# Skipping TensorE work for expert tiles that hold no tokens, with a per-tile live flag and conditional transposes, up-projections and down-projections

A Trainium2 kernel in raw Bass, reviewed for correctness before it was run.

## The reference

~~~python
import numpy as np
import jax
import jax.numpy as jnp
def _softmax(x, axis=-1):
    return jax.nn.softmax(x, axis=axis)
def _gelu(x):
    return jax.nn.gelu(x, approximate=True)
def _silu(x):
    return jax.nn.silu(x)
def _sigmoid(x):
    return jax.nn.sigmoid(x)
def _layernorm(x, axis=-1, eps=1e-05):
    m = jnp.mean(x, axis=axis, keepdims=True)
    v = jnp.var(x, axis=axis, keepdims=True)
    return (x - m) / jnp.sqrt(v + eps)
def _scatter_add(tgt, idx, src, axis=0):
    return tgt.at[idx].add(src)
def _segment_sum(src, seg, n):
    return jax.ops.segment_sum(src, seg, n)
kernel_name = 'mk_recurrent_d1_jaxref_r4_32292f'
def setup_inputs(seed: int=0):
    np.random.seed(seed)
    _w = jnp.asarray
    def _L0_attn_setup():
        import jax, jax.numpy as jnp
        import numpy as np
        B_, L_, D_RES, D_INNER, N_STATE, K_CONV = (2, 256, 256, 128, 64, 3)
        def _causal_dwconv(x, w, b):
            xt = jnp.transpose(x, (0, 2, 1))
            k = w.shape[-1]
            out = jax.lax.conv_general_dilated(xt, w, (1,), [(k - 1, 0)], feature_group_count=w.shape[0])
            return jnp.transpose(out, (0, 2, 1)) + b
        def _s6(u, W_delta, b_delta, W_B, W_C, A_log, D):
            A = -jnp.exp(A_log)
            delta = jax.nn.softplus(u @ W_delta + b_delta)
            Bm = u @ W_B
            Cm = u @ W_C
            def step(h, inputs):
                u_t, d_t, b_t, c_t = inputs
                dA = jnp.exp(d_t[..., None] * A)
                h = dA * h + (d_t * u_t)[..., None] * b_t[:, None, :]
                y = jnp.einsum('bdn,bn->bd', h, c_t)
                return (h, y)
            h0 = jnp.zeros((u.shape[0], A.shape[0], A.shape[1]), u.dtype)
            xs = (jnp.swapaxes(u, 0, 1), jnp.swapaxes(delta, 0, 1), jnp.swapaxes(Bm, 0, 1), jnp.swapaxes(Cm, 0, 1))
            _, ys = jax.lax.scan(step, h0, xs)
            return jnp.swapaxes(ys, 0, 1) + u * D
        key = jax.random.key(seed)
        ks = jax.random.split(key, 8)
        s = lambda k, shp, sc: jax.random.normal(k, shp, dtype=jnp.float32) * sc
        return {'x': s(ks[0], (B_, L_, D_RES), 1.0), 'ln_gamma': jnp.ones((D_RES,), jnp.float32), 'ln_beta': jnp.zeros((D_RES,), jnp.float32), 'W_up': s(ks[1], (D_RES, 2 * D_INNER), 0.02), 'b_up': jnp.zeros((2 * D_INNER,), jnp.float32), 'conv_w': s(ks[2], (D_INNER, 1, K_CONV), 0.2), 'conv_b': jnp.zeros((D_INNER,), jnp.float32), 'W_delta': s(ks[3], (D_INNER, D_INNER), 0.02), 'b_delta': jnp.full((D_INNER,), -4.0, jnp.float32), 'W_B': s(ks[4], (D_INNER, N_STATE), 0.02), 'W_C': s(ks[5], (D_INNER, N_STATE), 0.02), 'A_log': jnp.log(jnp.broadcast_to(jnp.arange(1, N_STATE + 1, dtype=jnp.float32), (D_INNER, N_STATE))).copy(), 'D': jnp.ones((D_INNER,), jnp.float32), 'W_down': s(ks[6], (D_INNER, D_RES), 0.02), 'b_down': jnp.zeros((D_RES,), jnp.float32)}
    _L0_attn_in = _L0_attn_setup()
    def _L0_ffn_setup():
        import jax, jax.numpy as jnp
        import numpy as np
        W_SCALE = 0.02
        TOP_K = 2
        key = jax.random.key(seed)
        ks = jax.random.split(key, 5)
        B, S, H, I, E = (2, 256, 256, 1024, 8)
        return {'x': jax.random.normal(ks[0], (B, S, H), dtype=jnp.float32), 'gate': jax.random.normal(ks[1], (H, E), dtype=jnp.float32) * W_SCALE, 'experts_w1': jax.random.normal(ks[2], (E, H, I), dtype=jnp.float32) * W_SCALE, 'experts_w2': jax.random.normal(ks[3], (E, I, H), dtype=jnp.float32) * W_SCALE, 'experts_w3': jax.random.normal(ks[4], (E, H, I), dtype=jnp.float32) * W_SCALE}
    _L0_ffn_in = _L0_ffn_setup()
    _d = {'L0_attn_x': _L0_attn_in['x'], 'L0_attn_ln_gamma': _L0_attn_in['ln_gamma'], 'L0_attn_ln_beta': _L0_attn_in['ln_beta'], 'L0_attn_W_up': _L0_attn_in['W_up'], 'L0_attn_b_up': _L0_attn_in['b_up'], 'L0_attn_conv_w': _L0_attn_in['conv_w'], 'L0_attn_conv_b': _L0_attn_in['conv_b'], 'L0_attn_W_delta': _L0_attn_in['W_delta'], 'L0_attn_b_delta': _L0_attn_in['b_delta'], 'L0_attn_W_B': _L0_attn_in['W_B'], 'L0_attn_W_C': _L0_attn_in['W_C'], 'L0_attn_A_log': _L0_attn_in['A_log'], 'L0_attn_D': _L0_attn_in['D'], 'L0_attn_W_down': _L0_attn_in['W_down'], 'L0_attn_b_down': _L0_attn_in['b_down'], 'L0_ffn_gate': _L0_ffn_in['gate'], 'L0_ffn_experts_w1': _L0_ffn_in['experts_w1'], 'L0_ffn_experts_w2': _L0_ffn_in['experts_w2'], 'L0_ffn_experts_w3': _L0_ffn_in['experts_w3']}
    _x0 = _d['L0_attn_x']
    _d['L0_attn_x'] = jax.random.normal(jax.random.fold_in(jax.random.key(seed), 1), (1, 4096, 256), dtype=_x0.dtype)
    del _x0
    return _d
def reference(L0_attn_x, L0_attn_ln_gamma, L0_attn_ln_beta, L0_attn_W_up, L0_attn_b_up, L0_attn_conv_w, L0_attn_conv_b, L0_attn_W_delta, L0_attn_b_delta, L0_attn_W_B, L0_attn_W_C, L0_attn_A_log, L0_attn_D, L0_attn_W_down, L0_attn_b_down, L0_ffn_gate, L0_ffn_experts_w1, L0_ffn_experts_w2, L0_ffn_experts_w3):
    def _L0_attn_ref(x, ln_gamma, ln_beta, W_up, b_up, conv_w, conv_b, W_delta, b_delta, W_B, W_C, A_log, D, W_down, b_down):
        import jax, jax.numpy as jnp
        import numpy as np
        B_, L_, D_RES, D_INNER, N_STATE, K_CONV = (2, 256, 256, 128, 64, 3)
        def _causal_dwconv(x, w, b):
            xt = jnp.transpose(x, (0, 2, 1))
            k = w.shape[-1]
            out = jax.lax.conv_general_dilated(xt, w, (1,), [(k - 1, 0)], feature_group_count=w.shape[0])
            return jnp.transpose(out, (0, 2, 1)) + b
        def _s6(u, W_delta, b_delta, W_B, W_C, A_log, D):
            A = -jnp.exp(A_log)
            delta = jax.nn.softplus(u @ W_delta + b_delta)
            Bm = u @ W_B
            Cm = u @ W_C
            def step(h, inputs):
                u_t, d_t, b_t, c_t = inputs
                dA = jnp.exp(d_t[..., None] * A)
                h = dA * h + (d_t * u_t)[..., None] * b_t[:, None, :]
                y = jnp.einsum('bdn,bn->bd', h, c_t)
                return (h, y)
            h0 = jnp.zeros((u.shape[0], A.shape[0], A.shape[1]), u.dtype)
            xs = (jnp.swapaxes(u, 0, 1), jnp.swapaxes(delta, 0, 1), jnp.swapaxes(Bm, 0, 1), jnp.swapaxes(Cm, 0, 1))
            _, ys = jax.lax.scan(step, h0, xs)
            return jnp.swapaxes(ys, 0, 1) + u * D
        mu = jnp.mean(x, -1, keepdims=True)
        var = jnp.mean((x - mu) ** 2, -1, keepdims=True)
        y = (x - mu) * jax.lax.rsqrt(var + 1e-05) * ln_gamma + ln_beta
        up = y @ W_up + b_up
        left, right = jnp.split(up, 2, axis=-1)
        left = jax.nn.silu(_causal_dwconv(left, conv_w, conv_b))
        left = _s6(left, W_delta, b_delta, W_B, W_C, A_log, D)
        gated = left * jax.nn.silu(right)
        return x + gated @ W_down + b_down
    def _L0_ffn_ref(x, gate, experts_w1, experts_w2, experts_w3):
        import jax, jax.numpy as jnp
        import numpy as np
        W_SCALE = 0.02
        TOP_K = 2
        E = experts_w1.shape[0]
        router_logits = jnp.einsum('bsh,he->bse', x, gate)
        routing_weights, selected = jax.lax.top_k(router_logits, TOP_K)
        routing_weights = jax.nn.softmax(routing_weights, axis=-1)
        onehot = jax.nn.one_hot(selected, E, dtype=x.dtype)
        tok_w = jnp.einsum('bsk,bske->bse', routing_weights, onehot)
        g = jnp.einsum('bsh,ehi->ebsi', x, experts_w1)
        u = jnp.einsum('bsh,ehi->ebsi', x, experts_w3)
        hid = jax.nn.silu(g) * u
        eo = jnp.einsum('ebsi,eih->ebsh', hid, experts_w2)
        out = jnp.einsum('ebsh,bse->bsh', eo, tok_w)
        return out
    x = L0_attn_x
    xn = _layernorm(x, axis=-1)
    s = _L0_attn_ref(xn, L0_attn_ln_gamma, L0_attn_ln_beta, L0_attn_W_up, L0_attn_b_up, L0_attn_conv_w, L0_attn_conv_b, L0_attn_W_delta, L0_attn_b_delta, L0_attn_W_B, L0_attn_W_C, L0_attn_A_log, L0_attn_D, L0_attn_W_down, L0_attn_b_down)
    g = _silu(_L0_ffn_ref(xn, L0_ffn_gate, L0_ffn_experts_w1, L0_ffn_experts_w2, L0_ffn_experts_w3))
    x = x + s * g
    return x
_drawn_inputs = setup_inputs
def setup_inputs(seed=0):
    import zlib
    import numpy as np
    out = dict(_drawn_inputs(seed))
    spreads = {'L0_attn_ln_gamma': (1.0, 0.2),
     'L0_attn_ln_beta': (0.0, 0.1),
     'L0_attn_b_up': (0.0, 0.1),
     'L0_attn_conv_b': (0.0, 0.1),
     'L0_attn_b_delta': (-4.0, 0.2),
     'L0_attn_D': (1.0, 0.2),
     'L0_attn_b_down': (0.0, 0.1)}
    factors = {}
    for name, (base, spread) in spreads.items():
        noise = np.random.default_rng([zlib.crc32(name.encode()), seed]).standard_normal(out[name].shape)
        drawn = base * np.exp(spread * noise) if base else spread * noise
        out[name] = jnp.asarray(drawn.astype(out[name].dtype))
    for name, factor in factors.items():
        out[name] = (out[name] * factor).astype(out[name].dtype)
    return out
~~~

## The kernel before

This version passed the check below.

Parts that the change does not touch are left out, as marked.

~~~python
from contextlib import ExitStack
import numpy as np
import concourse.bass as bass
from concourse import mybir
P = 128
T, D, E, I, N = 4096, 256, 8, 1024, 64
NT = T // P
CH = 512
NC = T // CH
TC = CH // P
PAIRS = P // 2
QUADS = PAIRS // 4
SLOT = 256
SH = SLOT // P
TILES = 2 * T // SLOT + E
KS = I // P
WROW = 2 * 2 * P + D
ROW = D + 2
BODY = 2
BODIES = NC // BODY
AHEAD = BODY
LATE = AHEAD
ITS = BODY * PAIRS
BT = TILES // BODIES
PADS = 2 * SH
TR = 4
H_RING, P_RING, A_RING, B_RING = 8, 8, 4, 2
YH_RING = 6
EPS = 1e-5
F32, F32R, I32, U32 = mybir.dt.float32, mybir.dt.float32r, mybir.dt.int32, mybir.dt.uint32
ALU, ACT, AX = mybir.AluOpType, mybir.ActivationFunctionType, mybir.AxisListType
ds = bass.ds
assert TILES % BODIES == 0 and BT % 2 == 0
def body_turns():
    turns = []
    for i in range(BT):
        for k in range(KS):
            if k == TR:
                turns.append(("rows", i + 1, 0))
            turns.append(("step", i, k))
    for j in range(BODY):
        for n, kind in enumerate(("delta", "b", "c")):
            turns.insert(HALF_TURNS * j + 14 + 3 * n, (kind, j, 0))
    return turns
HALF_TURNS = (BT * (KS + 1) + 3 * BODY) // BODY
TURNS = body_turns()
FIRST_SCAN = dict(conv=11, tanh=15, silu=16, log=20, clip=20, b=24, c=28, split=23, store=34)
def body_order():
    order, done, late = [], 0, None
    for s in range(ITS):
        order.append(("mult", s, 0))
        if late is not None:
            order.append(("gate", late, 0))
        order.append(("scan", s, 0))
        if late is not None:
            order.append(("hid", late, 0))
        late = None
        if done < (s + 1) * len(TURNS) // ITS:
            order.append(("turn", done, 0))
            late = done if TURNS[done][0] == "step" else None
            done += 1
        for name, parts in (("conv", 3), ("silu", 3), ("clip", 1), ("log", 2), ("split", 9), ("store", 1)):
            at = s % PAIRS - FIRST_SCAN[name]
            if 0 <= at < parts:
                order.append((name, s // PAIRS, at))
    return order + [("gate", late, 0), ("hid", late, 0)]
def mamba_and_experts(nc, x, gam, bet, w_up, b_up, conv_w, conv_b, w_dl, b_dl, w_b2, w_c2, a_log,
                      dvec, w_dn, b_dn, gate, w_all, c_ident, c_upper, c_pick, c_win, c_first,
                      c_start, c_token, out):
    with ExitStack() as ctx:
        def sb(name, shape, dt=F32):
            return ctx.enter_context(nc.sbuf_tensor(name, shape, dt))
        def sem(name):
            return ctx.enter_context(nc.semaphore(name))
        x_sorted = nc.dram_tensor("x_sorted", [(TILES + 2) * SLOT, ROW], F32).ap()
        results = nc.dram_tensor("results", [2 * T + PADS * P, D], F32).ap()
        parts_d = nc.dram_tensor("parts_d", [4, P, T], F32).ap()
        tails_d = nc.dram_tensor("tails_d", [P, 2, T], F32).ap()
# ... lines 79 to 82 left out
        c_now = sb("c_now", [P, BODY, CH])
        wring = sb("wring", [P, KS, WROW])
        arena = sb("arena", [P, (H_RING + P_RING + A_RING + B_RING) * CH])
        stack = sb("stack", [P, 2, 4, CH], F32R)
        pick = sb("pick", [P, QUADS, P], F32R)
        tails = sb("tails", [P, 2, CH])
        carry = sb("carry", [P, PAIRS])
        a_neg = sb("a_neg", [P, PAIRS])
        xg = sb("xg", [P, SH, D])
        goal = sb("goal", [P, BT, SH, 2])
        xgT = sb("xgT", [P, 2, 2, SLOT])
        o_sb = sb("o_sb", [P, SH, D])
        th = sb("th", [P, 2, SLOT])
        gt = sb("gt", [P, SLOT])
        hid = sb("hid", [P, 4, SLOT])
        ident = sb("ident", [P, P])
        ones = sb("ones", [P, P])
        win = sb("win", [P, 62])
        first = sb("first", [P, E])
        start = sb("start", [P, TILES])
        token = sb("token", [P, NT])
        wdl = sb("wdl", [P, P])
        wbc = sb("wbc", [P, 2, P])
        wdn = sb("wdn", [P, D])
        gsb = sb("gsb", [P, 2, E])
        vec = sb("vec", [P, 12])
        half = sb("half", [P, 5])
        bdn = sb("bdn", [P, D])
        row_i = sb("row_i", [P, TILES], I32)
        new_i = sb("new_i", [P, TILES], I32)
        wup = hid[:, 0:2, :]
        upper, cpick = hid[:, 2, 0:P], hid[:, 2, P:P + 32]
        yh = wring[:, :, :].rearrange("p k c -> p (k c)").rearrange("p (n c) -> p n c", c=D)
        gated = tails[:, 0, :]
        colsT = (c_now, tails)
        ring = arena[:, :].rearrange("p (r t) -> p r t", t=CH)
        h_ring, p_ring = ring[:, 0:H_RING, :], ring[:, H_RING:H_RING + P_RING, :]
        a_ring = ring[:, H_RING + P_RING:H_RING + P_RING + A_RING, :]
        b_ring = ring[:, H_RING + P_RING + A_RING:, :]
        pad_rows = arena[:, 0:PADS * ROW].rearrange("p (v c) -> p v c", c=ROW)
        stat = ring[:, 14, 0:6 * NT].rearrange("p (n k) -> p n k", k=6)
        mv = ring[:, 14, 192:192 + 2 * NT].rearrange("p (n k) -> p n k", k=2)
        rs, ve, root = (ring[:, 14, 256 + NT * k:256 + NT * (k + 1)] for k in range(3))
        prob, slot_i, dest_i = (ring[:, 15, 2 * NT * k:2 * NT * (k + 1)].rearrange("p (k n) -> p k n", k=2) for k in range(3))
        slot_i, dest_i = slot_i.bitcast(U32), dest_i.bitcast(U32)
        def small(k, n=NT * E):
            return ring[:, 16 + k // 2, (k % 2) * 256:(k % 2) * 256 + n]
        def stage(k, name):
            at = dict(cv=0, dlt=0, hilo3=0, thl=1, ud=1, thr=2, sr=2, u=3, hilo2=3, ex=4, hilo0=4, ln=5, hilo1=5,
                      wm=6, du=6)[name]
            return spare[:, at, :] if k == LATE else ring[:, 7 * k + at, :]
        def of_chunk(rep, c, at):
            return rep[:, :, :].rearrange("p c t -> p (c t)")[:, ds(c * (CH + 2) + at, CH)]
        def rows_of(slot):
            return ring[:, slot:slot + 2, :].rearrange("p a t -> p (a t)").rearrange("p (n c) -> p n c", c=D)
        banks = [ctx.enter_context(nc.psum_tensor(f"bank{i}", [P, 512], F32)) for i in range(8)]
        dl_bank, du_bank, y_bank = banks[0:2], banks[2:4], banks[4]
        gu_bank, o_bank = banks[5:7], banks[7]
        u_banks = ((banks[0], banks[2], banks[3]), (banks[1], banks[2], banks[3]),
                   [gu_bank[TURNS.index((kind, 0, 0)) % 2] for kind in ("delta", "b", "c")])
        rows_bank = gu_bank[TURNS.index(("rows", BT, 0)) % 2]
        s_x = [sem(f"s_x{i}") for i in range(4)]
        s_cst, s_pad, s_ones, s_pre = (sem(k) for k in ("s_cst", "s_pad", "s_ones", "s_pre"))
# ... lines 146 to 155 left out
        s_dn, s_add, s_bias = (sem(k) for k in ("s_dn", "s_add", "s_bias"))
        s_w = [sem(f"s_w{i}") for i in range(KS)]
        s_xg, s_tr = sem("s_xg"), sem("s_tr")
        s_gu, s_xgT, s_th, s_gt, s_hid = (sem(k) for k in ("s_gu", "s_xgT", "s_th", "s_gt", "s_hid"))
        s_o, s_oev = sem("s_o"), sem("s_oev")
        s_res = sem("s_res")
        s_ld = [sem("s_ld0"), sem("s_ld1")]
        s_st = [sem("s_st0"), sem("s_st1")]
        s_f, s_tf, s_mix, s_fin = (sem(k) for k in ("s_f", "s_tf", "s_mix", "s_fin"))
        ORDER = body_order()
        CONSTS = 22
        KD = 7
        STORES = 16 * 6
        def ge(eng, s, b, per_body, n):
            if isinstance(b, int) and b * per_body + n <= 0:
                return
            eng.wait_ge(s, b * per_body + n)
        def bodies(eng, body):
            body(0, ORDER)
            with eng.Fori(1, BODIES - 1) as b:
                body(b, ORDER)
            body(BODIES - 1, [o for o in ORDER if o[0] not in FIRST_SCAN
                              and not (o[0] == "turn" and TURNS[o[1]][0] in ("delta", "b", "c"))])
        def begun(b):
            return not isinstance(b, int) or b > 0
        def coming(b, j):
            return b * BODY + AHEAD + j
        def in_pairs(eng, step):
            for c in range(2):
                step(c, c)
            with eng.Fori(1, NC // 2 - 1) as p:
                for k in range(2):
                    step(2 * p + k, k)
            for c in range(NC - 2, NC):
                step(c, c % 2)
        def after(eng, s, n):
            if not isinstance(n, int) or n > 0:
                eng.wait_ge(s, n)
        def half_of(c, k):
            return c // 2 if isinstance(c, int) else (c - k) // 2
        block = ctx.enter_context(nc.Block())
        @block.sync
        def _(sp):
            for q in range(4):
                sp.dma_start(xn[:, 8 * q:8 * q + 8, 0:D],
                             x[0, 1024 * q:1024 * q + 1024, :].rearrange("(n p) c -> p n c", p=P)).then_inc(s_x[q], 16)
            for dst, src in ((ident[:, :], c_ident), (upper, c_upper), (win[:, :], c_win),
                             (first[:, :], c_first), (start[:, :], c_start), (cpick, c_pick), (token[:, :], c_token),
                             (wup, w_up.rearrange("(h p) c -> p h c", p=P)), (wdl[:, :], w_dl),
# ... lines 205 to 211 left out
            for k in range(PADS):
                sp.dma_start(x_sorted.rearrange("(q v p) c -> v p q c", p=P, v=PADS)[k],
                             pad_rows[:, k, :].unsqueeze(1).broadcast_to([P, (TILES + 2) * SH // PADS, ROW])).then_inc(s_pre, 16)
            def store_parts(c, k):
                sp.wait_ge(s_dlt, (c + 1) * KD)
# ... lines 217 to 222 left out
            def load_stack(b, k):
                if isinstance(b, int) and b == 0:
                    sp.wait_ge(s_partd[k], STORES)
                else:
                    sp.wait_ge(s_partd[LATE], STORES * (BODY * (b - 1) + k + 1))
                for n in range(4):
# ... lines 229 to 231 left out
            def body(b, order):
                ge(sp, s_sel, b, ITS, -PAIRS)
                load_stack(b, 0)
                for kind, i, r in order:
                    if kind == "scan" and i == 8:
                        ge(sp, s_sel, b, ITS, 0)
                        load_stack(b, 1)
                    if kind == "scan" and i % PAIRS == 16:
                        k = i // PAIRS
                        ge(sp, s_add, b, 2 * BODY, 2 * k)
                        sp.dma_start(tails[:, :, :], tails_d[:, :, ds((b * BODY + k) * CH, CH)]).then_inc(s_tails, 16)
                    if kind == "store":
                        store_parts(coming(b, i), LATE)
                    if kind == "turn" and TURNS[i][0] == "step" and TURNS[i][2] == 0:
                        i = TURNS[i][1]
                        row = sp.value_load(row_i[0:1, ds(b * BT + i, 1)], min_val=0, max_val=(E - 1) * KS)
                        new = sp.value_load(new_i[0:1, ds(b * BT + i, 1)], min_val=0, max_val=1)
                        with sp.If(new > 0):
# ... lines 250 to 260 left out
            sp.wait_ge(s_partd[LATE], STORES * (NC - AHEAD))
            sp.wait_ge(s_res, 16 * SH * TILES)
            def load_rows(c, k):
                after(sp, s_fin, c - 1)
# ... lines 265 to 278 left out
        def _(pool):
            pool.wait_ge(s_slot, 1)
            pool.wait_ge(s_pre, 16 * PADS)
            for k in range(2):
# ... lines 283 to 287 left out
                for n in range(NT):
                    pool.indirect_dma_start(x_sorted, bass.IndirectOffsetOnAxis(slot_i[:, k, n:n + 1], 0),
                                            xn[:, n, :], None).then_inc(s_scat, 16)
            pool.wait_ge(s_bcev, 2 * AHEAD)
            pool.wait_ge(s_scat, 16 * 2 * NT)
            def scatter_results(i):
                for s in range(SH):
                    pool.indirect_dma_start(results, bass.IndirectOffsetOnAxis(goal[:, i % BT, s, 0:1].bitcast(U32), 0),
                                            o_sb[:, s, :], None).then_inc(s_res, 16)
            def body(b, order):
                due = None
# ... lines 299 to 319 left out
            bodies(pool, body)
            pool.wait_ge(s_oev, TILES)
            scatter_results(TILES - 1)
            def add_choices(c, k):
# ... lines 324 to 327 left out
        def _(act):
# ... lines 329 to 392 left out
            def load_rows(b, i):
# ... lines 394 to 398 left out
                act.dma_start(goal[:, i % BT, :, :], x_sorted[ds(first_row, SLOT), D:ROW].rearrange("(s p) c -> p s c", p=P)
                              ).then_inc(s_xg, 16)
            def evict_rows(b, i, bank):
                ge(act, s_tr, b, BT, i + 1)
                act.activation(xgT[:, i % 2, :, :].rearrange("p h t -> p (h t)"), bank[:, :], ACT.Copy).then_inc(s_xgT, 1)
            act.wait_ge(s_scat, 16 * 2 * NT)
            load_rows(0, 0)
# ... lines 406 to 418 left out
            def body(b, order):
                with_coming = not (isinstance(b, int) and b == BODIES - 1)
                for kind, i, r in order:
# ... lines 422 to 440 left out
                    elif kind == "turn":
                        turn, t, kk = TURNS[i]
                        if turn == "rows":
                            evict_rows(b, t, gu_bank[i % 2])
                            load_rows(b, t + 1)
                        elif turn == "delta":
                            softplus(coming(b, t), LATE, 0)
                        elif turn == "step":
                            k = KS * t + kk
                            ge(act, s_gu, b, BT * KS, k + 1)
                            ge(act, s_gt, b, BT * KS, k - 1)
                            act.activation(th[:, k % 2, :], gu_bank[i % 2][:, 0:SLOT], ACT.Tanh,
                                           scale=0.5).then_inc(s_th, 1)
                            if kk == 1 and (begun(b) or t > 0):
                                evict_out(b, t - 1)
            bodies(act, body)
# ... lines 457 to 462 left out
            in_pairs(act, tanh_mix)
            act.wait_ge(s_xg, 32 * (TILES + 2))
        @block.vector
        def _(v):
# ... lines 467 to 471 left out
            def inverse_deviation(k):
                stat_step(v.tensor_scalar(ve, mv[:, :, 1], EPS, None, ALU.add))
                v.wait_ge(s_root, k + 1)
                stat_step(v.reciprocal(rs, root))
# ... lines 476 to 479 left out
            def moments(waits):
                for n in range(NT):
                    if waits and n % 8 == 0:
                        v.wait_ge(s_x[n // 8], 16)
                    ins = v.bn_stats(stat[:, n, :], xn[:, n, 0:D])
# ... lines 485 to 487 left out
                stat_step(ins)
            moments(True)
            inverse_deviation(0)
            for n in range(NT):
                ins = v.tensor_scalar(xn[:, n, 0:D], xn[:, n, 0:D], mv[:, n, 0:1], rs[:, n:n + 1], ALU.subtract, ALU.mult)
                if n % TC == TC - 1 and n < NT - 1:
                    ins.then_inc(s_norm1, 1)
            stat_step(ins)
# ... lines 496 to 508 left out
            for k in range(PADS):
                ins = v.tensor_scalar(pad_rows[:, k, D:D + 1].bitcast(U32), token[:, 0:1], float(2 * T + k * P), None, ALU.add)
            ins.then_inc(s_pad, 1)
            v.memset(carry[:, :], 0.0)
            v.memset(c_rep[:, 0, 0:2], 0.0)
            v.tensor_scalar(half[:, 0:3], vec[:, 6:9], 0.5, None, ALU.mult)
            v.tensor_scalar(half[:, 3:4], vec[:, 9:10], 0.5, None, ALU.mult)
            v.tensor_scalar(half[:, 4:5], vec[:, 5:6], 0.5, None, ALU.mult).then_inc(s_setup, 1)
            n_rt = [0]
            def link(ins):
# ... lines 519 to 522 left out
            def ne(a):
                return a.rearrange("p (n e) -> p n e", e=E)
            def wide(a):
                return a.unsqueeze(2).broadcast_to([P, NT, E])
            lg, cand, hot1, hot2, msk = small(0), small(1), small(5), small(6), small(7)
            m1, m2, den = small(2, NT), ring[:, 17, 32:64], ring[:, 17, 64:96]
# ... lines 529 to 544 left out
            iv, xv, sv = (a.rearrange("p (e n) -> p e n", n=NT) for a in (incl, excl, slotf))
            cnt, pad, ends, shift, need = (ring[:, 17, 96 + 8 * k:104 + 8 * k] for k in range(5))
            v.wait_ge(s_cnt, 2)
            v.wait_ge(s_ones, 1)
            link(v.tensor_tensor_scan(out=incl, data0=small(11), data1=banks[7][:, 256:512], initial=0.0,
                                      op0=ALU.mult, op1=ALU.add))
            link(v.tensor_tensor(excl, incl, banks[7][:, 256:512], ALU.subtract))
            link(v.tensor_tensor(cnt, iv[:, :, NT - 1], xv[:, :, 0], ALU.subtract))
            te = ring[:, 16, 0:E * TILES].rearrange("p (e t) -> p e t", t=TILES)
            link(v.tensor_tensor(te, start[:, :].unsqueeze(1).broadcast_to([P, E, TILES]),
                                 cnt.unsqueeze(2).broadcast_to([P, E, TILES]), ALU.is_lt))
            link(v.tensor_reduce(need, te, AX.X, ALU.add))
            link(v.tensor_scalar(pad, need, float(SLOT), None, ALU.mult))
            link(v.tensor_tensor_scan(out=ends, data0=ones[:, 0:E], data1=pad, initial=0.0, op0=ALU.mult, op1=ALU.add))
            link(v.tensor_tensor(shift, ends, pad, ALU.subtract))
            link(v.tensor_tensor(shift, shift, xv[:, :, 0], ALU.subtract))
            link(v.tensor_tensor(slotf, excl, banks[7][:, 0:256], ALU.add))
            link(v.tensor_tensor(sv, sv, shift.unsqueeze(2).broadcast_to([P, E, NT]), ALU.add))
            for k, hot in enumerate((hot1, hot2)):
                link(v.tensor_tensor(ne(tmp), ne(hot), slotf.rearrange("p (e n) -> p n e", n=NT), ALU.mult))
                link(v.tensor_reduce(den, ne(tmp), AX.X, ALU.add))
                link(v.tensor_copy(slot_i[:, k, :], den))
            tl = ring[:, 16, 0:TILES * E].rearrange("p (t e) -> p t e", e=E)
            te2, new = ring[:, 16, 400:400 + TILES], ring[:, 16, 450:450 + TILES]
            link(v.tensor_tensor(tl, start[:, :].unsqueeze(2).broadcast_to([P, TILES, E]),
                                 ends.unsqueeze(1).broadcast_to([P, TILES, E]), ALU.is_ge))
            link(v.tensor_reduce(te2, tl, AX.X, ALU.add))
            link(v.tensor_scalar(te2, te2, float(E - 1), float(KS), ALU.min, ALU.mult))
            v.memset(new[:, 0:1], 1.0)
            link(v.tensor_tensor(new[:, 1:TILES], te2[:, 1:TILES], te2[:, 0:TILES - 1], ALU.not_equal))
            v.tensor_copy(row_i[:, :], te2)
            link(v.tensor_copy(new_i[:, :], new))
            v.wait_ge(s_rex2, 1)
            link(v.tensor_scalar(den, ratio, 1.0, None, ALU.add))
            link(v.reciprocal(den, den))
            link(v.tensor_scalar(prob[:, 0, :], den, 0.5, None, ALU.mult))
            v.tensor_tensor(prob[:, 1, :], prob[:, 0, :], ratio, ALU.mult)
            for k in range(2):
                v.tensor_scalar(dest_i[:, k, :], token[:, :], float(k * T), None, ALU.add)
            v.tensor_scalar(xn[:, :, D].bitcast(U32), token[:, :], 0.0, None, ALU.add)
            v.tensor_copy(xn[:, :, D + 1], prob[:, 0, :]).then_inc(s_slot, 1)
            v.wait_ge(s_slot, 1)
            def conv(c, k, tap):
                cv = stage(k, "cv")
                if tap == 0:
                    if k == LATE:
                        after(v, s_partd[LATE], STORES * (c - AHEAD))
                    v.wait_ge(s_lrev, c + 1)
                    v.tensor_scalar(cv, of_chunk(c_rep, c, 2), half[:, 2:3], half[:, 3:4], ALU.mult, ALU.add).then_inc(s_cvs, 1)
                else:
                    v.wait_ge(s_cvs, 2 * c + tap)
                    v.scalar_tensor_tensor(out=cv, in0=of_chunk(c_rep, c, 2 - tap), scalar=half[:, 2 - tap:3 - tap],
                                           in1=cv, op0=ALU.mult, op1=ALU.add).then_inc(s_cvs if tap == 1 else s_cv, 1)
            def silu(c, k, part):
                if part == 0:
# ... lines 600 to 602 left out
                elif part == 1:
                    v.scalar_tensor_tensor(out=stage(k, "sr"), in0=stage(k, "thr"), scalar=1.0, in1=b_rep[:, ds(c * CH, CH)],
                                           op0=ALU.add, op1=ALU.mult).then_inc(s_ud, 1)
                else:
                    v.wait_ge(s_u, c + 1)
                    v.wait_ge(s_ud, 2 * c + 1)
# ... lines 609 to 613 left out
            def split(c, k, part):
# ... lines 615 to 637 left out
                elif part == 7:
                    v.wait_ge(s_bc, 2 * c + 2)
                    v.tensor_copy(hilo[2], du).then_inc(s_dlt, 1)
                else:
                    v.wait_ge(s_dlt, base + 6)
                    v.tensor_tensor(hilo[3], du, hilo[2].bitcast(F32), ALU.subtract).then_inc(s_dlt, 1)
# ... lines 644 to 656 left out
            v.wait_ge(s_aneg, 1)
            v.tensor_scalar(a_neg[:, :], a_neg[:, :], -1.0, None, ALU.mult).then_inc(s_setup, 1)
            v.wait_ge(s_bcev, 2 * AHEAD)
            for k in range(AHEAD):
# ... lines 661 to 681 left out
            def body(b, order):
                for kind, i, r in order:
# ... lines 684 to 689 left out
                    elif kind == "scan":
                        s = i
                        if begun(b) or s > 0:
                            scan(b, s - 1)
                        if begun(b) or s >= PAIRS:
                            k = s // PAIRS - 1
                            if s % PAIRS == 5:
# ... lines 697 to 705 left out
                    elif kind == "split":
                        split(coming(b, i), LATE, r)
                    elif kind in ("gate", "hid"):
                        _, t, kk = TURNS[i]
                        k = KS * t + kk
                        if kind == "gate":
                            ge(v, s_th, b, BT * KS, k + 1)
                            ge(v, s_hid, b, BT * KS, k)
                            v.scalar_tensor_tensor(out=gt[:, :], in0=th[:, k % 2, :], scalar=1.0,
                                                   in1=gu_bank[i % 2][:, 0:SLOT], op0=ALU.add, op1=ALU.mult).then_inc(s_gt, 1)
                        else:
                            ge(v, s_gt, b, BT * KS, k + 1)
                            ge(v, s_o, b, BT * KS, k - 3)
                            v.tensor_tensor(hid[:, k % 4, :], gt[:, :], gu_bank[i % 2][:, SLOT:2 * SLOT],
                                            ALU.mult).then_inc(s_hid, 1)
            bodies(v, body)
# ... lines 722 to 738 left out
        def _(pe):
            pe.wait_ge(s_cst, 16 * CONSTS)
            def transpose_chunk(src, n0, c):
                for h in range(2):
                    for n in range(TC):
                        ins = pe.transpose(banks[2 * (c % 2) + h][:, n * P:(n + 1) * P], src[:, n0 + n, h * P:(h + 1) * P],
                                           ident[:, :])
                return ins
            def logits(c):
                pe.wait_ge(s_xev, c + 1)
# ... lines 749 to 753 left out
            for c in range(NC):
                if c < NC - 1:
                    pe.wait_ge(s_norm1, c + 1)
                else:
                    pe.wait_ge(s_stat, 9)
                after(pe, s_xev, c - 1)
# ... lines 760 to 771 left out
            def counts():
                pe.wait_ge(s_cnt, 1)
                pe.wait_ge(s_ones, 1)
                pe.matmul(banks[7][:, 0:256], upper, small(7), start=True, stop=True)
                pe.matmul(banks[7][:, 256:512], ones[:, :], small(7), start=True, stop=True).then_inc(s_cnt, 1)
            for c in range(NC):
                pe.wait_ge(s_norm2, c + 1)
                after(pe, s_yev, c - 1)
                if c < 2:
                    pe.wait_ge(s_xev, NC - 1 + c)
                transpose_chunk(yh, (c % YH_RING) * TC, c).then_inc(s_ytr, 1)
                if c > 0:
                    left_right(c - 1)
                if c == 3:
                    counts()
            left_right(NC - 1)
            def product(c, k, m):
                if m == 0:
                    pe.wait_ge(s_u, c + 1)
                w = wdl[:, :] if m == 0 else wbc[:, m - 1, :]
                pe.matmul(u_banks[k][m][:, :], w, stage(k, "u"), start=True, stop=True).then_inc(s_bc if m else s_dp, 1)
            pe.wait_ge(s_yev, NC)
            for c in range(AHEAD):
                for m in range(3):
                    if c and m == 1:
                        pe.wait_ge(s_bcev, 2)
                    product(c, c, m)
            pe.wait_ge(s_bcev, 2 * AHEAD)
            pe.wait_ge(s_dlt, KD * AHEAD)
            pe.wait_ge(s_lrev, NC)
            pe.wait_ge(s_setup, 3)
            def reduce_quad(b, q):
                i = q % QUADS
                ge(pe, s_hc, b, ITS, 4 * q + 4)
                if i == 0:
                    ge(pe, s_add, b, 2 * BODY, 2 * (q // QUADS))
                for g in range(4):
                    ins = pe.matmul(y_bank[32 * g:32 * g + 32, :], win[:, 30 - 2 * i:62 - 2 * i],
                                    p_ring[:, (4 * q + g) % P_RING, :], start=(i == 0), stop=(i == QUADS - 1),
                                    skip_group_check=True)
                ins.then_inc(s_red, 1)
            def down(b, k, h):
                ge(pe, s_gated, b, BODY, k + 1)
                if h:
                    ge(pe, s_add, b, 2 * BODY, 2 * k + 1)
                for n in range(2):
                    ins = pe.matmul(y_bank[:, n * D:(n + 1) * D], gated[:, (2 * h + n) * P:(2 * h + n + 1) * P], wdn[:, :],
                                    start=True, stop=True)
                ins.then_inc(s_dn, 1)
            def expert_out(b, k):
                i, r = k // KS, k % KS
                ge(pe, s_hid, b, BT * KS, k + 1)
                if r == 0:
                    ge(pe, s_oev, b, BT, i)
                for s in range(SH):
                    ins = pe.matmul(o_bank[:, s * D:(s + 1) * D], hid[:, k % 4, s * P:(s + 1) * P],
                                    wring[:, r, 4 * P:WROW], start=(r == 0 and s == 0), stop=(r == KS - 1),
                                    skip_group_check=True)
                ins.then_inc(s_o, 1)
            def transpose_rows(b, i, bank):
                ge(pe, s_xg, b, 32 * BT, 32 * (i + 1))
                for h in range(2):
                    for s in range(SH):
                        ins = pe.transpose(bank[:, h * SLOT + s * P:h * SLOT + (s + 1) * P],
                                           xg[:, s, h * P:(h + 1) * P], ident[:, :])
                ins.then_inc(s_tr, 1)
            def bank_free(b, n, last):
                n -= 2
                while last and n >= 0 and TURNS[n][0] in ("delta", "b", "c"):
                    n -= 2
                kind, t, k = TURNS[n]
                if n < 0:
                    t -= BT
                if kind == "step":
                    ge(pe, s_hid, b, BT * KS, KS * t + k + 1)
                elif kind == "rows":
                    ge(pe, s_xgT, b, BT, t + 1)
                elif kind == "delta":
                    pe.wait_ge(s_dlt, KD * coming(b, t) + 1)
                else:
                    pe.wait_ge(s_bcev, 2 * coming(b, t) + 1 + "bc".index(kind))
            def body(b, order):
                last = isinstance(b, int) and b == BODIES - 1
                for kind, i, _ in order:
                    if kind == "scan":
                        s = i
                        g, i16, par = s % 4, (s % PAIRS) // 4, s // PAIRS
                        if s % PAIRS == 0:
                            ge(pe, s_stack[par], b, 64, 64)
                        ge(pe, s_exp, b, ITS, s - 1)
                        ge(pe, s_bm, b, ITS, s - 1)
                        for rows, bank in ((slice(0, 64), dl_bank), (slice(64, P), du_bank)):
                            ins = pe.matmul(bank[s % 2][:, :], pick[rows, i16, :], stack[rows, par, g, :], start=True, stop=True)
                        ins.then_inc(s_sel, 1)
                        at = s % PAIRS
                        if at % 4 == 3 and at != 7 and (begun(b) or s > 3):
                            reduce_quad(b, s // 4 - 1)
                        if at in (6, 8) and (begun(b) or s > PAIRS):
                            down(b, s // PAIRS - 1, at // 2 - 3)
                        if at == 9:
                            reduce_quad(b, s // 4 - 2)
                    elif kind == "turn":
                        turn, t, kk = TURNS[i]
                        k = KS * t + kk
                        if turn == "step" and (begun(b) or k > 1):
                            expert_out(b, k - 2)
                        bank_free(b, i, last)
                        if turn == "rows":
                            transpose_rows(b, t, gu_bank[i % 2])
                        elif turn == "step":
                            if kk == 0:
                                ge(pe, s_xgT, b, BT, t + 1)
                            ge(pe, s_w[kk], b, 16 * BT, 16 * (t + 1))
                            for m in range(2):
                                for h in range(2):
                                    ins = pe.matmul(gu_bank[i % 2][:, m * SLOT:(m + 1) * SLOT],
                                                    wring[:, kk, (2 * m + h) * P:(2 * m + h + 1) * P],
                                                    xgT[:, t % 2, h, :], start=(h == 0), stop=(h == 1))
                            ins.then_inc(s_gu, 1)
                        else:
                            product(coming(b, t), LATE, ("delta", "b", "c").index(turn))
            transpose_rows(0, 0, rows_bank)
            bodies(pe, body)
            reduce_quad(BODIES, -1)
            expert_out(BODIES, -2)
            expert_out(BODIES, -1)
            down(BODIES, -1, 0)
            down(BODIES, -1, 1)
def kernel(**inputs):
    import concourse.bacc as bacc
    from concourse.bass_utils import run_bass_kernel_spmd as run
    a = {k: np.ascontiguousarray(v) for k, v in inputs.items()}
    at, ff = "L0_attn_", "L0_ffn_"
    def cols(v, n):
        return np.ascontiguousarray(v.reshape(n, P).T)
    pq = np.arange(P)
    w1 = a[ff + "experts_w1"].reshape(E, 2, P, KS, P).transpose(0, 3, 2, 1, 4)
    w3 = a[ff + "experts_w3"].reshape(E, 2, P, KS, P).transpose(0, 3, 2, 1, 4)
    arrays = dict(
        x=a[at + "x"], gam=cols(a[at + "ln_gamma"], 2), bet=cols(a[at + "ln_beta"], 2), w_up=a[at + "W_up"],
        b_up=cols(a[at + "b_up"], 2), conv_w=a[at + "conv_w"].reshape(P, 3), conv_b=a[at + "conv_b"].reshape(P, 1),
        w_dl=a[at + "W_delta"], b_dl=a[at + "b_delta"].reshape(P, 1),
        w_b2=np.concatenate([a[at + "W_B"]] * 2, 1), w_c2=np.concatenate([a[at + "W_C"]] * 2, 1),
        a_log=np.ascontiguousarray(a[at + "A_log"].reshape(4, QUADS, 2, N).transpose(2, 3, 1, 0).reshape(P, PAIRS)),
        dvec=a[at + "D"].reshape(P, 1), w_dn=a[at + "W_down"], b_dn=a[at + "b_down"], gate=a[ff + "gate"],
        w_all=np.concatenate([np.stack([w1, w3], 3).reshape(E * KS, P, 4 * P),
                              a[ff + "experts_w2"].reshape(E * KS, P, D)], 2),
        c_ident=np.eye(P, dtype=np.float32), c_upper=np.triu(np.ones((P, P), np.float32), 1),
        c_pick=(pq[:, None] % 32 == np.arange(32)[None, :]).astype(np.float32),
        c_win=(np.arange(62)[None, :] == 30 + pq[:, None] // 64).astype(np.float32),
        c_first=np.tile(np.arange(E, 0, -1, dtype=np.float32), (P, 1)),
        c_start=np.tile(np.arange(TILES, dtype=np.float32) * SLOT, (P, 1)),
# ... lines 924 to 926 left out
    args = [nc.dram_tensor(f"in_{k}", v.shape, F32, kind="ExternalInput").ap() for k, v in arrays.items()]
    out = nc.dram_tensor("out", (1, T, D), F32, kind="ExternalOutput").ap()
    mamba_and_experts(nc, *args, out)
    r = run(nc, [{f"in_{k}": v for k, v in arrays.items()}], core_ids=[0])
    return r.results[0]["out"]
~~~

## The change

The 40 expert tiles are a worst case: 8192 routed rows fill between 32 and 39 tiles, and the rest hold only padding. The vector engine now derives a 0/1 flag per tile, `live_i`, while it builds the routing tables. TensorE loads the flag for tiles from `FULL` = 32 onward and runs that tile's transposes and matmuls only when it is set. Otherwise it raises the same semaphore by one, so every other engine keeps its schedule, and the padding tile's result goes to rows that nothing reads.

~~~diff
--- before.py
+++ after.py
@@ -22,8 +22,9 @@
 LATE = AHEAD
 ITS = BODY * PAIRS
 BT = TILES // BODIES
 PADS = 2 * SH
+FULL = 2 * T // SLOT
 TR = 4
 H_RING, P_RING, A_RING, B_RING = 8, 8, 4, 2
 YH_RING = 6
 EPS = 1e-5
@@ -109,8 +110,9 @@
         half = sb("half", [P, 5])
         bdn = sb("bdn", [P, D])
         row_i = sb("row_i", [P, TILES], I32)
         new_i = sb("new_i", [P, TILES], I32)
+        live_i = sb("live_i", [P, TILES], I32)
         wup = hid[:, 0:2, :]
         upper, cpick = hid[:, 2, 0:P], hid[:, 2, P:P + 32]
         yh = wring[:, :, :].rearrange("p k c -> p (k c)").rearrange("p (n c) -> p n c", c=D)
         gated = tails[:, 0, :]
@@ -568,8 +570,10 @@
             te2, new = ring[:, 16, 400:400 + TILES], ring[:, 16, 450:450 + TILES]
             link(v.tensor_tensor(tl, start[:, :].unsqueeze(2).broadcast_to([P, TILES, E]),
                                  ends.unsqueeze(1).broadcast_to([P, TILES, E]), ALU.is_ge))
             link(v.tensor_reduce(te2, tl, AX.X, ALU.add))
+            link(v.tensor_scalar(new, te2, float(E), None, ALU.is_lt))
+            link(v.tensor_copy(live_i[:, :], new))
             link(v.tensor_scalar(te2, te2, float(E - 1), float(KS), ALU.min, ALU.mult))
             v.memset(new[:, 0:1], 1.0)
             link(v.tensor_tensor(new[:, 1:TILES], te2[:, 1:TILES], te2[:, 0:TILES - 1], ALU.not_equal))
             v.tensor_copy(row_i[:, :], te2)
@@ -799,8 +803,21 @@
             pe.wait_ge(s_bcev, 2 * AHEAD)
             pe.wait_ge(s_dlt, KD * AHEAD)
             pe.wait_ge(s_lrev, NC)
             pe.wait_ge(s_setup, 3)
+            live = {}
+            def if_live(b, t, products, done):
+                t, b = t % BT, b + t // BT
+                if not isinstance(b, int) or b * BT + t < FULL:
+                    products().then_inc(done, 1)
+                    return
+                tile = b * BT + t
+                if tile not in live:
+                    live[tile] = pe.value_load(live_i[0:1, tile:tile + 1], min_val=0, max_val=1)
+                with pe.If(live[tile] > 0):
+                    products().then_inc(done, 1)
+                with pe.Else():
+                    pe.sem_inc(done, 1)
             def reduce_quad(b, q):
                 i = q % QUADS
                 ge(pe, s_hc, b, ITS, 4 * q + 4)
                 if i == 0:
@@ -822,20 +839,27 @@
                 i, r = k // KS, k % KS
                 ge(pe, s_hid, b, BT * KS, k + 1)
                 if r == 0:
                     ge(pe, s_oev, b, BT, i)
-                for s in range(SH):
-                    ins = pe.matmul(o_bank[:, s * D:(s + 1) * D], hid[:, k % 4, s * P:(s + 1) * P],
-                                    wring[:, r, 4 * P:WROW], start=(r == 0 and s == 0), stop=(r == KS - 1),
-                                    skip_group_check=True)
-                ins.then_inc(s_o, 1)
+                def products():
+                    for s in range(SH):
+                        ins = pe.matmul(o_bank[:, s * D:(s + 1) * D], hid[:, k % 4, s * P:(s + 1) * P],
+                                        wring[:, r, 4 * P:WROW], start=(r == 0 and s == 0), stop=(r == KS - 1),
+                                        skip_group_check=True)
+                    return ins
+                if_live(b, i, products, s_o)
             def transpose_rows(b, i, bank):
                 ge(pe, s_xg, b, 32 * BT, 32 * (i + 1))
-                for h in range(2):
-                    for s in range(SH):
-                        ins = pe.transpose(bank[:, h * SLOT + s * P:h * SLOT + (s + 1) * P],
-                                           xg[:, s, h * P:(h + 1) * P], ident[:, :])
-                ins.then_inc(s_tr, 1)
+                def products():
+                    for h in range(2):
+                        for s in range(SH):
+                            ins = pe.transpose(bank[:, h * SLOT + s * P:h * SLOT + (s + 1) * P],
+                                               xg[:, s, h * P:(h + 1) * P], ident[:, :])
+                    return ins
+                if isinstance(b, int) and b * BT + i == TILES:
+                    pe.sem_inc(s_tr, 1)
+                else:
+                    if_live(b, i, products, s_tr)
             def bank_free(b, n, last):
                 n -= 2
                 while last and n >= 0 and TURNS[n][0] in ("delta", "b", "c"):
                     n -= 2
@@ -881,14 +905,16 @@
                         elif turn == "step":
                             if kk == 0:
                                 ge(pe, s_xgT, b, BT, t + 1)
                             ge(pe, s_w[kk], b, 16 * BT, 16 * (t + 1))
-                            for m in range(2):
-                                for h in range(2):
-                                    ins = pe.matmul(gu_bank[i % 2][:, m * SLOT:(m + 1) * SLOT],
-                                                    wring[:, kk, (2 * m + h) * P:(2 * m + h + 1) * P],
-                                                    xgT[:, t % 2, h, :], start=(h == 0), stop=(h == 1))
-                            ins.then_inc(s_gu, 1)
+                            def products():
+                                for m in range(2):
+                                    for h in range(2):
+                                        ins = pe.matmul(gu_bank[i % 2][:, m * SLOT:(m + 1) * SLOT],
+                                                        wring[:, kk, (2 * m + h) * P:(2 * m + h + 1) * P],
+                                                        xgT[:, t % 2, h, :], start=(h == 0), stop=(h == 1))
+                                return ins
+                            if_live(b, t, products, s_gu)
                         else:
                             product(coming(b, t), LATE, ("delta", "b", "c").index(turn))
             transpose_rows(0, 0, rows_bank)
             bodies(pe, body)
~~~

## The check

The check is the build for the chip, then a run in the instruction-level simulator with its race detector on. The run must end, and the outputs must be finite and agree with the reference within bounds. The ways it can end:

A. it passes
B. a data race: two accesses to the same memory (SBUF, PSUM or DRAM) that nothing orders, a PSUM bank conflict among them
C. a semaphore race: a wait that different increments can meet, or an increment or clear that is not ordered with a wait and can change what the wait sees
D. deadlock or hang: instructions wait on each other for ever, whether the build finds the cycle, the simulator stops, or the run times out
E. NaN or inf turns up in an output or on the way
F. wrong values: finite, but they differ from the reference by more than the check allows
G. a read of memory that was never written or still holds another tile's data, or an access out of bounds
H. the build refuses the kernel: no space, an operand or instruction that the hardware rules do not allow, or a check of the builder such as low-precision accumulation
I. the chip stops the program with an error

## The review, before the run

**Flag computation.** Dead tiles have `te2` = 8, so `is_lt` E gives 0. `te2` is clamped only after the linked `tensor_copy(live_i, new)`. The memset of `new[:, 0:1]` also follows that link. Safe.

**Flag visibility on PE.** The vector engine scales `a_neg` and increments `s_setup` after the linked copy. PE waits `s_setup` 3 before any `value_load`. Safe.

**Indices.** Tiles 32..39 occur only in the unrolled body b=3 and in the code after it.
- `expert_out(b, -2)` maps to t=9, b-1. At b=3 that is tile 29, which is unconditional.
- `expert_out(BODIES, -1)` maps to tile 39.
- The symbolic bodies cover b=1 and b=2, always live.
- `transpose_rows(3, 10)` is tile 40 and takes the bare increment.

Each flag is first loaded outside any `If`.

**Counts.** Both branches add exactly one to `s_tr`, `s_gu` or `s_o`, so no wait starves.

**Stale data.** Dead tiles read old `gu_bank` and `o_bank` contents. All were written earlier, are finite and have no feedback. The results go to padding destinations. `start=` on `o_bank` matters only for live tiles.

**Bank reuse.** `bank_free` stays outside the conditional. A dead `s_gu` increment therefore still follows the DVE's last read two turns back, so ACT and DVE do not meet in a bank through that path.

**Order of increments where live tiles end.** A live step increments when its matmul completes. A dead step uses `pe.sem_inc`, a sequencer operation. The Trainium skill's PSUM page says the sequencer waits only for earlier instructions to be dispatched, so such an increment does not signal their completion. Let tile i be the last live one.

- `s_tr`: the dead transpose of i+1 comes at step 4 of tile i. PE has by then waited `s_xgT` for tile i, which follows the live `s_tr` increment. Ordered.
- `s_o`: the first dead increment has r=0 and sits behind `ge(pe, s_oev, b, BT, i)`, the eviction of the previous tile. That eviction needs the last live product. Ordered, which also protects `hid` and `wring`.
- `s_gu`: the last live step is k=8i+7 and the next is dead, k=8i+8. Before the dead increment PE waits `s_hid` ≥ 8i+7 in `expert_out(k-2)`. `bank_free` gives the same number, since two turns back is step 8i+6. The `s_xgT` and `s_w[0]` waits concern older work.
- The scan between these turns, `ge(pe, s_exp, b, ITS, s - 1)` and its `s_bm` twin, concerns earlier selects. No visible wait covers step 8i+7.

ACT's tanh for step 8i+7 waits `s_gu` ≥ 8i+8. That value should mean the live matmul finished. The dead `sem_inc` can supply the same count while the matmul is outstanding. Two unordered increments can meet one wait, and tanh could read a bank that PE is writing. From 8i+9 on, `bank_free` waits `s_hid` ≥ 8i+8, so only this one boundary is open.

There is a lucky boundary. In the last body a dropped "c" turn has index 68, between local tile 6 step 7 (index 67) and tile 7 step 0 (index 69). There `bank_free` looks at step 7 itself. If exactly 37 tiles are live, the gap closes. Eight random remainders most often give 36 live tiles, with 35 and 37 next.

**Least trusted place.** `if_live(b, t, products, s_gu)` at the first dead step. The doubt is whether the detector separates sequencer increments from matmul completions. A lesser doubt is whether the builder accepts `value_load`, `If` and `Else` on PE; SP already uses `value_load` and `If`.

A 0.36, B 0.07, C 0.43, D 0.03, E 0.02, F 0.02, G 0.02, H 0.04, I 0.01

Forecast: C

## The result

The version failed with a semaphore race.

~~~text
SemaphoreRace: PE (I-19751) increments semaphore 167:s_gu from 280 to 281 and is not ordered after Activation (I-8578)'s wait for it >= 280, which can be met by PE (I-19720) (incremented it to 280) and also by this update: on hardware the wait may pass after either.
~~~

## The repair

A later version passed the same check. Against the failing version:

~~~diff
--- before.py
+++ after.py
@@ -799,30 +799,30 @@
                 for m in range(3):
                     if c and m == 1:
                         pe.wait_ge(s_bcev, 2)
                     product(c, c, m)
             pe.wait_ge(s_bcev, 2 * AHEAD)
             pe.wait_ge(s_dlt, KD * AHEAD)
             pe.wait_ge(s_lrev, NC)
             pe.wait_ge(s_setup, 3)
             live = {}
-            def if_live(b, t, products, done):
+            def if_live(b, t, products, bank, done):
                 t, b = t % BT, b + t // BT
                 if not isinstance(b, int) or b * BT + t < FULL:
                     products().then_inc(done, 1)
                     return
                 tile = b * BT + t
                 if tile not in live:
                     live[tile] = pe.value_load(live_i[0:1, tile:tile + 1], min_val=0, max_val=1)
                 with pe.If(live[tile] > 0):
                     products().then_inc(done, 1)
                 with pe.Else():
-                    pe.sem_inc(done, 1)
+                    pe.matmul(bank[:, 0:2], ident[:, :], ident[:, 0:2], start=True, stop=True).then_inc(done, 1)
             def reduce_quad(b, q):
                 i = q % QUADS
                 ge(pe, s_hc, b, ITS, 4 * q + 4)
                 if i == 0:
                     ge(pe, s_add, b, 2 * BODY, 2 * (q // QUADS))
                 for g in range(4):
                     ins = pe.matmul(y_bank[32 * g:32 * g + 32, :], win[:, 30 - 2 * i:62 - 2 * i],
                                     p_ring[:, (4 * q + g) % P_RING, :], start=(i == 0), stop=(i == QUADS - 1),
                                     skip_group_check=True)
@@ -840,31 +840,31 @@
                 ge(pe, s_hid, b, BT * KS, k + 1)
                 if r == 0:
                     ge(pe, s_oev, b, BT, i)
                 def products():
                     for s in range(SH):
                         ins = pe.matmul(o_bank[:, s * D:(s + 1) * D], hid[:, k % 4, s * P:(s + 1) * P],
                                         wring[:, r, 4 * P:WROW], start=(r == 0 and s == 0), stop=(r == KS - 1),
                                         skip_group_check=True)
                     return ins
-                if_live(b, i, products, s_o)
+                if_live(b, i, products, o_bank, s_o)
             def transpose_rows(b, i, bank):
                 ge(pe, s_xg, b, 32 * BT, 32 * (i + 1))
                 def products():
                     for h in range(2):
                         for s in range(SH):
                             ins = pe.transpose(bank[:, h * SLOT + s * P:h * SLOT + (s + 1) * P],
                                                xg[:, s, h * P:(h + 1) * P], ident[:, :])
                     return ins
                 if isinstance(b, int) and b * BT + i == TILES:
-                    pe.sem_inc(s_tr, 1)
+                    products().then_inc(s_tr, 1)
                 else:
-                    if_live(b, i, products, s_tr)
+                    if_live(b, i, products, bank, s_tr)
             def bank_free(b, n, last):
                 n -= 2
                 while last and n >= 0 and TURNS[n][0] in ("delta", "b", "c"):
                     n -= 2
                 kind, t, k = TURNS[n]
                 if n < 0:
                     t -= BT
                 if kind == "step":
                     ge(pe, s_hid, b, BT * KS, KS * t + k + 1)
@@ -907,19 +907,19 @@
                                 ge(pe, s_xgT, b, BT, t + 1)
                             ge(pe, s_w[kk], b, 16 * BT, 16 * (t + 1))
                             def products():
                                 for m in range(2):
                                     for h in range(2):
                                         ins = pe.matmul(gu_bank[i % 2][:, m * SLOT:(m + 1) * SLOT],
                                                         wring[:, kk, (2 * m + h) * P:(2 * m + h + 1) * P],
                                                         xgT[:, t % 2, h, :], start=(h == 0), stop=(h == 1))
                                 return ins
-                            if_live(b, t, products, s_gu)
+                            if_live(b, t, products, gu_bank[i % 2], s_gu)
                         else:
                             product(coming(b, t), LATE, ("delta", "b", "c").index(turn))
             transpose_rows(0, 0, rows_bank)
             bodies(pe, body)
             reduce_quad(BODIES, -1)
             expert_out(BODIES, -2)
             expert_out(BODIES, -1)
             down(BODIES, -1, 0)
             down(BODIES, -1, 1)
~~~

## Which parts matter

Each of these was run through the same check:

- the repair without its part at lines 819 to 819 (from `pe.sem_inc(done, 1)`) of the failing version: failed with a semaphore race, as before

## Why

**The fault.** In `if_live`, a live tile raises the semaphore with `products().then_inc(done, 1)`, on completion of its last matmul. A tile without tokens raises the same semaphore with `pe.sem_inc(done, 1)`, an instruction of the sequencer. The PSUM page of the Trainium skill says that the sequencer waits only until earlier engine instructions are dispatched. Where a dead step follows a live one and no wait of PE orders the two, the second increment can therefore come before the first.

**The numbers.** Each step adds one to `s_gu`, with 80 steps per body. In body 3, `ge(act, s_gu, b, BT * KS, k + 1)` is 240 + k + 1, so the wait for 280 is the tanh of k = 39. That is local tile 4, step 7, or tile 34. The increment from 280 to 281 is k = 40, step 0 of tile 35.

In `TURNS` these steps have indices 47 and 48. Before the increment of turn 48, PE passes these waits:
- `expert_out(b, 38)` waits `s_hid` ≥ 279.
- `bank_free` looks at turn 46, which is step k = 38, and again waits `s_hid` ≥ 279.
- `s_xgT` ≥ 36 concerns the eviction of tile 35's transposed rows, and `s_w[0]` ≥ 576 concerns weights.
- `body_order` puts turn 47 after scan 63 and turn 48 after scan 65. The selects of scans 64 and 65 wait on `s_exp` and `s_bm` up to 448, which is 64 increments into this body, and scan 64 also waits on `s_stack[1]`, which concerns loaded data.

`s_hid` ≥ 280 would prove that step 39 was finished with, but none of these waits asks for it. The message confirms that the others do not order the increment after ACT's wait either. The wait for 280 can be met by the matmul of step 39 or by the bare increment of step 40. In the second case tanh reads `gu_bank[1]` before PE's writes of that step are known to have ended.

The earlier version had the same lack of a PE wait and passed. There both increments came from matmuls, which complete in program order. Mixing the two kinds of increment is what opened the race.

**The repair.** The `Else` branch now issues a two-column matmul with `.then_inc(done, 1)`. Its increment fires on completion, behind the live matmuls, so the two increments land in order. This cures the ordering and does not merely quiet the checker. The write is safe for the gate banks because `bank_free` still stands before the conditional. For `o_bank`, the `s_oev` wait at r = 0 stands before it.

The run of parts decides: with `pe.sem_inc(done, 1)` kept in the `Else` branch and the rest of the repair applied, the race remains. The new `bank` parameter and the three changed calls only carry the bank to that matmul.

The change at tile 40, from `pe.sem_inc(s_tr, 1)` to `products().then_inc(s_tr, 1)`, does not cure this race by itself. By the wait chain it looks unnecessary. PE waits `s_xgT` for tile 39 at that tile's step 0, before the rows turn for tile 40, and ACT signals `s_xgT` after its own `s_tr` wait. Leaving that change out was not run.

**Not settled.** That tile 34 is the last live one, 35 in all, is inferred from 280 and 281; no run prints `live_i`. An extra wait on `s_hid` before the first dead step, keeping the bare increment, might also order the two; not run.

## On a chip

Yes, it could do harm: the bare increment can fire while the last live step's matmuls are still in flight, so ACT could read the bank that PE is writing. The skill's PSUM page describes this unsafe pattern and says that such a collision gives wrong data and a run that ends with status 1004. How often the timing would allow it here is not shown.

## The review in hindsight

The review named the cause and chose the right letter. The deciding step was to go through the three semaphores at the last live tile and ask which PE wait stands between the two increments. It found `s_tr` and `s_o` covered, and for `s_gu` wrote: "No visible wait covers step 8i+7." With i = 34 that is exactly the printed 280 and 281.

Its open question, "whether the detector separates sequencer increments from matmul completions", is answered by the message together with the run of parts.

Its claim that 37 live tiles would close the gap agrees with the turn indices but was not run. It guessed 36 live tiles as likeliest, while the message points to 35; the argument did not depend on that.

## What to carry to other kernels

When a branch replaces engine work by a bare semaphore increment, equal counts in both branches are not enough. A sequencer increment may overtake the completion increment of a matmul issued before it. At the border between the two kinds, look for a wait that proves the consumer has already passed the previous count. If there is none, one option is the repair's: put the increment on a small datapath instruction that completes in order behind the earlier work, as a matmul does on TensorE. Then check that instruction's own write against the readers of the memory it touches.
